# Sync-queue order of output stores and input loads in a hand-synchronised four-stage preact-conv and involution pipeline

A Trainium2 kernel in raw Bass, reviewed for correctness before it was run.

## The reference

~~~python
import numpy as np
import jax
import jax.numpy as jnp
def _softmax(x, axis=-1):
    return jax.nn.softmax(x, axis=axis)
def _gelu(x):
    return jax.nn.gelu(x, approximate=True)
def _silu(x):
    return jax.nn.silu(x)
def _sigmoid(x):
    return jax.nn.sigmoid(x)
def _layernorm(x, axis=-1, eps=1e-05):
    m = jnp.mean(x, axis=axis, keepdims=True)
    v = jnp.var(x, axis=axis, keepdims=True)
    return (x - m) / jnp.sqrt(v + eps)
def _scatter_add(tgt, idx, src, axis=0):
    return tgt.at[idx].add(src)
def _segment_sum(src, seg, n):
    return jax.ops.segment_sum(src, seg, n)
kernel_name = 'mk_conv_preact_d2_conv_nchw256_r4_2b1e96'
def setup_inputs(seed: int=0):
    np.random.seed(seed)
    _w = jnp.asarray
    def _rec_inputs():
        import jax
        import jax.numpy as jnp
        _gk = jax.random.key(seed)
        x = -0.0002091 + 1 * jax.random.normal(jax.random.fold_in(_gk, 1), (32, 64, 56, 56), jnp.float32)
        return x
    x = _rec_inputs()
    def _L0_conv_setup():
        import jax, jax.numpy as jnp
        import numpy as np
        from jax import lax
        EPS = 1e-05
        def _prelu(x, a):
            a = a[None, :, None, None]
            return jnp.where(x >= 0, x, a * x)
        def _bn(x, gamma, beta, mean, var):
            scale = (gamma / jnp.sqrt(var + EPS))[None, :, None, None]
            shift = (beta - gamma * mean / jnp.sqrt(var + EPS))[None, :, None, None]
            return x * scale + shift
        key = jax.random.key(seed)
        ks = jax.random.split(key, 13)
        B, C, H, W = (32, 64, 56, 56)
        O = 64
        return {'x': jax.random.normal(ks[0], (B, C, H, W), jnp.float32), 'dw_weight': jax.random.normal(ks[1], (C, 1, 3, 3), jnp.float32), 'prelu1_a': jax.random.uniform(ks[2], (C,), jnp.float32) * 0.25, 'bn1_gamma': jax.random.uniform(ks[3], (C,), jnp.float32) + 0.5, 'bn1_beta': jax.random.normal(ks[4], (C,), jnp.float32) * 0.1, 'bn1_mean': jax.random.normal(ks[5], (C,), jnp.float32) * 0.1, 'bn1_var': jax.random.uniform(ks[6], (C,), jnp.float32) + 0.5, 'pw_weight': jax.random.normal(ks[7], (O, C), jnp.float32), 'prelu2_a': jax.random.uniform(ks[8], (O,), jnp.float32) * 0.25, 'bn2_gamma': jax.random.uniform(ks[9], (O,), jnp.float32) + 0.5, 'bn2_beta': jax.random.normal(ks[10], (O,), jnp.float32) * 0.1, 'bn2_mean': jax.random.normal(ks[11], (O,), jnp.float32) * 0.1, 'bn2_var': jax.random.uniform(ks[12], (O,), jnp.float32) + 0.5}
    _L0_conv_all = _L0_conv_setup()
    _L0_conv_in = {k: v for k, v in _L0_conv_all.items() if k in ('dw_weight', 'prelu1_a', 'bn1_gamma', 'bn1_beta', 'bn1_mean', 'bn1_var', 'pw_weight', 'prelu2_a', 'bn2_gamma', 'bn2_beta', 'bn2_mean', 'bn2_var')}
    del _L0_conv_all
    def _L1_conv_setup():
        import jax, jax.numpy as jnp
        import numpy as np
        K = 3
        PAD = (K - 1) // 2
        def _extract_patches(x):
            B, C, H, Wd = x.shape
            xp = jnp.pad(x, ((0, 0), (0, 0), (PAD, PAD), (PAD, PAD)))
            patches = jnp.stack([xp[:, :, i:i + H, j:j + Wd] for i in range(K) for j in range(K)], axis=-1)
            return patches
        key = jax.random.key(seed)
        k1, k2, k3 = jax.random.split(key, 3)
        B, C, H, Wd = (4, 64, 32, 32)
        x = jax.random.normal(k1, (B, C, H, Wd), dtype=jnp.float32)
        W = jax.random.normal(k2, (C * K * K, C), dtype=jnp.float32) * (1.0 / np.sqrt(C))
        b = jax.random.normal(k3, (C * K * K,), dtype=jnp.float32) * 0.01
        return {'x': x, 'W': W, 'b': b}
    _L1_conv_all = _L1_conv_setup()
    _L1_conv_in = {k: v for k, v in _L1_conv_all.items() if k in ('W', 'b')}
    del _L1_conv_all
    return {'x': x, 'L0_conv_dw_weight': _L0_conv_in['dw_weight'], 'L0_conv_prelu1_a': _L0_conv_in['prelu1_a'], 'L0_conv_bn1_gamma': _L0_conv_in['bn1_gamma'], 'L0_conv_bn1_beta': _L0_conv_in['bn1_beta'], 'L0_conv_bn1_mean': _L0_conv_in['bn1_mean'], 'L0_conv_bn1_var': _L0_conv_in['bn1_var'], 'L0_conv_pw_weight': _L0_conv_in['pw_weight'], 'L0_conv_prelu2_a': _L0_conv_in['prelu2_a'], 'L0_conv_bn2_gamma': _L0_conv_in['bn2_gamma'], 'L0_conv_bn2_beta': _L0_conv_in['bn2_beta'], 'L0_conv_bn2_mean': _L0_conv_in['bn2_mean'], 'L0_conv_bn2_var': _L0_conv_in['bn2_var'], 'L1_conv_W': _L1_conv_in['W'], 'L1_conv_b': _L1_conv_in['b']}
def reference(x, L0_conv_dw_weight, L0_conv_prelu1_a, L0_conv_bn1_gamma, L0_conv_bn1_beta, L0_conv_bn1_mean, L0_conv_bn1_var, L0_conv_pw_weight, L0_conv_prelu2_a, L0_conv_bn2_gamma, L0_conv_bn2_beta, L0_conv_bn2_mean, L0_conv_bn2_var, L1_conv_W, L1_conv_b):
    import jax
    import jax.numpy as jnp
    def _L0_conv_ref(x, dw_weight, prelu1_a, bn1_gamma, bn1_beta, bn1_mean, bn1_var, pw_weight, prelu2_a, bn2_gamma, bn2_beta, bn2_mean, bn2_var):
        import jax, jax.numpy as jnp
        import numpy as np
        from jax import lax
        EPS = 1e-05
        def _prelu(x, a):
            a = a[None, :, None, None]
            return jnp.where(x >= 0, x, a * x)
        def _bn(x, gamma, beta, mean, var):
            scale = (gamma / jnp.sqrt(var + EPS))[None, :, None, None]
            shift = (beta - gamma * mean / jnp.sqrt(var + EPS))[None, :, None, None]
            return x * scale + shift
        C = x.shape[1]
        residual = x
        h = jnp.sign(x)
        h = jnp.sign(h)
        wd = jnp.sign(dw_weight)
        h = lax.conv_general_dilated(h, wd, window_strides=(1, 1), padding=((1, 1), (1, 1)), dimension_numbers=('NCHW', 'OIHW', 'NCHW'), feature_group_count=C)
        h = _prelu(h, prelu1_a)
        h = _bn(h, bn1_gamma, bn1_beta, bn1_mean, bn1_var)
        h = jnp.sign(h)
        wp = jnp.sign(pw_weight)
        h = jnp.einsum('bchw,oc->bohw', h, wp)
        h = _prelu(h, prelu2_a)
        h = _bn(h, bn2_gamma, bn2_beta, bn2_mean, bn2_var)
        return h + residual
    def _L1_conv_ref(x, W, b):
        import jax, jax.numpy as jnp
        import numpy as np
        K = 3
        PAD = (K - 1) // 2
        def _extract_patches(x):
            B, C, H, Wd = x.shape
            xp = jnp.pad(x, ((0, 0), (0, 0), (PAD, PAD), (PAD, PAD)))
            patches = jnp.stack([xp[:, :, i:i + H, j:j + Wd] for i in range(K) for j in range(K)], axis=-1)
            return patches
        B, C, H, Wd = x.shape
        filters = jnp.einsum('bchw,oc->bohw', x, W) + b[None, :, None, None]
        filters = filters.reshape(B, C, K * K, H, Wd).transpose(0, 1, 3, 4, 2)
        patches = _extract_patches(x)
        return jnp.sum(patches * filters, axis=-1)
    def _gn(v, G=32, eps=1e-05):
        B_, C_, H_, W_ = v.shape
        g = v.reshape(B_, G, C_ // G, H_, W_)
        m = jnp.mean(g, axis=(2, 3, 4), keepdims=True)
        s = jnp.var(g, axis=(2, 3, 4), keepdims=True)
        return ((g - m) / jnp.sqrt(s + eps)).reshape(v.shape)
    def _ln_c(v, eps=1e-06):
        m = jnp.mean(v, axis=1, keepdims=True)
        s = jnp.var(v, axis=1, keepdims=True)
        return (v - m) / jnp.sqrt(s + eps)
    def _ln_t(v, eps=1e-05):
        m = jnp.mean(v, axis=-1, keepdims=True)
        s = jnp.var(v, axis=-1, keepdims=True)
        return (v - m) / jnp.sqrt(s + eps)
    def _to_tokens(v):
        B_, C_, H_, W_ = v.shape
        return v.reshape(B_, C_, H_ * W_).transpose(0, 2, 1)
    def _from_tokens(t, like):
        B_, C_, H_, W_ = like.shape
        return t.transpose(0, 2, 1).reshape(B_, C_, H_, W_)
    x = x + _L0_conv_ref(_gn(x), L0_conv_dw_weight, L0_conv_prelu1_a, L0_conv_bn1_gamma, L0_conv_bn1_beta, L0_conv_bn1_mean, L0_conv_bn1_var, L0_conv_pw_weight, L0_conv_prelu2_a, L0_conv_bn2_gamma, L0_conv_bn2_beta, L0_conv_bn2_mean, L0_conv_bn2_var)
    x = x + _L1_conv_ref(_gn(x), L1_conv_W, L1_conv_b)
    return x
_drawn_inputs = setup_inputs
def setup_inputs(seed=0):
    import zlib
    import numpy as np
    out = dict(_drawn_inputs(seed))
    spreads = {}
    factors = {'L0_conv_bn2_beta': 3.037, 'L0_conv_bn2_mean': 3.323, 'L1_conv_b': 8.0}
    for name, (base, spread) in spreads.items():
        noise = np.random.default_rng([zlib.crc32(name.encode()), seed]).standard_normal(out[name].shape)
        drawn = base * np.exp(spread * noise) if base else spread * noise
        out[name] = jnp.asarray(drawn.astype(out[name].dtype))
    for name, factor in factors.items():
        out[name] = (out[name] * factor).astype(out[name].dtype)
    return out
~~~

## The kernel before

This version deadlocked:

~~~text
DeadlockException: Deadlock detected!
simulate(): machine quiescent with 21 timeline(s) still parked — deadlock:
  core 0 I-2481: parked on DeviceAcquire { device: Engine { engine: PE, component: WAIT_STAGE }, role: OTHER, parts: DeviceParts { mask: 65535, mode: 0 } }
  core 0 I-2481: parked on SemWait { wait: SyncWait { sync_type: semaphore, id: 157, ant_name: Some("prod_done"), wait_mode: sem_ge_reg, wait_value: None, wait_reg: Some("PE_tmp_2478") }, receive_overhead_ns: 29 }
  core 0 I-2482: parked on DeviceAcquire { device: Engine { engine: PE, component: WAIT_STAGE }, role: OTHER, parts: DeviceParts { mask: 65535, mode: 0 } }
  core 0 I-2483: parked on DeviceAcquire { device: Engine { engine: PE, component: WAIT_STAGE }, role: OTHER, parts: DeviceParts { mask: 65535, mode: 0 } }
  core 0 I-2484: parked on DeviceAcquire { device: Engine { engine: PE, component: WAIT_STAGE }, role: OTHER, parts: DeviceParts { mask: 65535, mode: 0 } }
  core 0 I-2485: parked on DeviceAcquire { device: Engine { engine: PE, component: WAIT_STAGE }, role: OTHER, parts: DeviceParts { mask: 65535, mode: 0 } }
  core 0 I-2486: parked on DeviceAcquire { device: Engine { engine: PE, component: WAIT_STAGE }, role: OTHER, parts: DeviceParts { mask: 65535, mode: 0 } }
  core 0 I-2487: parked on DeviceAcquire { device: Engine { engine: PE, component: WAIT_STAGE }, role: OTHER, parts: DeviceParts { mask: 65535, mode: 0 } }
[cut]
~~~

~~~python
from contextlib import ExitStack
import concourse.bass as bass
from concourse import mybir
F32 = mybir.dt.float32
BF16 = mybir.dt.bfloat16
FP16 = mybir.dt.float16
U32 = mybir.dt.uint32
ALU = mybir.AluOpType
ACT = mybir.ActivationFunctionType
AX = mybir.AxisListType
P = 128
RING = 4
EPS = 1e-5
G_SCALE = 2.0 ** 9
W_TOP = 2.0 ** 14
def preact_involution_kernel(nc, x, dw, a1, gam1, bet1, mu1, var1, pw, a2, gam2, bet2, mu2, var2, W, b, out):
    B, C, H, WD = x.shape
    KK = 9
    NPIX = H * WD
    TILES = B * C // P
    ROWS = 7
    CH = ROWS * WD
    CHUNKS = H // ROWS
    QUARTERS = CHUNKS // 2
    QP = 2 * CH
    QR = 2 * ROWS
    HP, WP = H + 2, WD + 2
    UNITS = QUARTERS * KK
    SLOTS = 3
    ADDS = 6
    N_GROUP = 2 * NPIX
    assert P == 2 * C and TILES % RING == 0 and UNITS % SLOTS == 0 and CH <= 512
    x_t = x.rearrange("(n s) c h w -> n (s c) (h w)", s=2)
    out_t = out.rearrange("(n s) c h w -> n (s c) (h w)", s=2)
    with ExitStack() as ctx:
        def sb(name, shape, dt):
            return ctx.enter_context(nc.sbuf_tensor(name, shape, dt))
        def sem(name):
            return ctx.enter_context(nc.semaphore(name))
        xb = sb("xb", [P, RING, NPIX], F32)
        signs = sb("signs", [P, HP, WP], BF16)
        q = sb("q", [P, 2, HP, WP], F32)
        g_hi = sb("g_hi", [P, NPIX], FP16)
        g_lo = sb("g_lo", [P, NPIX], FP16)
        stack = sb("stack", [P, 2, 2, NPIX], FP16)
        unused = sb("unused", [P, NPIX], BF16)
        ab = sb("ab", [P, 2, 2, CH], BF16)
        relu = sb("relu", [P, 2, CH], BF16)
        prod = sb("prod", [P, 2, KK, QP], F32)
        ob = sb("ob", [P, 2, QP], F32)
        st = sb("st", [P, RING, 16], F32)
        ident = sb("ident", [P, P], FP16)
        ident_bf = sb("ident_bf", [P, P], BF16)
        pw_k = sb("pw_k", [P, P], BF16)
        dw_diag = sb("dw_diag", [P, KK, P], BF16)
        pw_block = sb("pw_block", [P, P], BF16)
        pw_a = sb("pw_a", [P, P], BF16)
        pw_b = sb("pw_b", [P, P], BF16)
        w_hi = sb("w_hi", [P, KK, C], FP16)
        w_lo = sb("w_lo", [P, KK, C], FP16)
        bias = sb("bias", [P, KK], F32)
        prm = sb("prm", [P, 10], F32)
        col = sb("col", [P, 32], F32)
        minus_half = sb("minus_half", [P, 2], F32)
        st_bf = sb("st_bf", [P, 1], BF16)
        dws = sb("dws", [P, KK], F32)
        w_raw = prod[:, 0, 0, 0:KK * C]
        w_n = prod[:, 0, 1, 0:KK * C]
        dup_hi = prod[:, 0, 2, :].bitcast(FP16)[:, 0:KK * P].rearrange("p (k d i) -> p k d i", k=KK, d=2)
        dup_lo = prod[:, 0, 4, :].bitcast(FP16)[:, 0:KK * P].rearrange("p (k d i) -> p k d i", k=KK, d=2)
        pw_raw = prod[:, 0, 6, 0:C]
        dw_raw = prod[:, 0, 7, 0:KK]
        b_raw = prod[:, 0, 8, 0:KK]
        tap_ps = ctx.enter_context(nc.psum_tensor("tap_ps", [P, SLOTS, 2, 512], F32))
        dw_ps = ctx.enter_context(nc.psum_tensor("dw_ps", [P, 512], F32))
        pw_ps = ctx.enter_context(nc.psum_tensor("pw_ps", [P, 512], F32))
        A1, GAM1, BET1, MU1, VAR1, A2, GAM2, BET2, MU2, VAR2 = range(10)
        (RS1, RS2, S1, T1, S2, T2, SA, SG, TAU, NTAU, A_SC, A_BI, B_SC, B_BI, CL_A, CL_B, ST_T, C1, C2, NEG_K, Z_BI,
         WMAX, WPOW, WINV, G_UP, G_DOWN, WSC, TMP, VE1, VE2) = range(30)
        SUM0, SH0, NM0, SQ0, SHV0, VAR0, RP0, R0, ZS, ZB = range(10)
        SUM1, NM1, SQ1, RP1, QS, QB = range(10, 16)
        SHM = sb("shm", [P, RING, 4], F32)
        def c_(n):
            return col[:, n:n + 1]
        def p_(n):
            return prm[:, n:n + 1]
        params_in, weights_in = sem("params_in"), sem("weights_in")
        ident_ready, pads_ready, half_ready = sem("ident_ready"), sem("pads_ready"), sem("half_ready")
        pool_set, dve_set, act_set = sem("pool_set"), sem("dve_set"), sem("act_set")
        var_eps_ready, rs_ready, ab_bias_ready, signs_ready = sem("var_eps_ready"), sem("rs_ready"), sem("ab_bias_ready"), sem("signs_ready")
        dup_ready, w_turned, pw_turned, k_ready, pwk_ready = sem("dup_ready"), sem("w_turned"), sem("pw_turned"), sem("k_ready"), sem("pwk_ready")
        weights_ready, consts_ready, w_copied = sem("weights_ready"), sem("consts_ready"), sem("w_copied")
        x_loaded = [sem(f"x_loaded{i}") for i in range(RING)]
        sum0_done, nm0_done, sq0_done, var0_done, r0_done = sem("sum0_done"), sem("nm0_done"), sem("sq0_done"), sem("var0_done"), sem("r0_done")
        signs_done, z_done = sem("signs_done"), sem("z_done")
        sum1_done, nm1_done, sq1_done, var1_done, r1_done = sem("sum1_done"), sem("nm1_done"), sem("sq1_done"), sem("var1_done"), sem("r1_done")
        shuffled = [sem(f"shuffled{i}") for i in range(4)]
        pow0_done, pow1_done, r0_step, r1_step = sem("pow0_done"), sem("pow1_done"), sem("r0_step"), sem("r1_step")
        q_done = sem("q_done")
        hi_done, lo_done = sem("hi_done"), sem("lo_done")
        stacked = [sem("stacked0"), sem("stacked1")]
        dw_ready, ab_done, clamped, pw_ready, relu_done, y_done, x1_done = (
            sem("dw_ready"), sem("ab_done"), sem("clamped"), sem("pw_ready"), sem("relu_done"), sem("y_done"), sem("x1_done"))
        taps_ready, prod_done, added = sem("taps_ready"), sem("prod_done"), sem("added")
        dma_added = [sem(f"dma_added{i}") for i in range(3)]
        stored = [sem("stored0"), sem("stored1")]
        def wait(eng, s, value):
            if isinstance(value, int) and value <= 0:
                return
            eng.wait_ge(s, value)
        def wait_apart(eng, s, value):
            if not isinstance(value, int):
                value = eng.to_reg(value)
                eng.wait_ge(consts_ready, 1)
            wait(eng, s, value)
        class Tile:
            def __init__(self, h, off):
                self.h, self.off = h, off
                self.slot, self.par = off % RING, off % 2
            def count(self, per, plus=0):
                return self.h * (RING * per) + (self.off * per + plus)
            def rounds(self, per=16):
                return self.h * per + (self.off // RING + 1) * per
            def index(self):
                return self.h * RING + self.off
        def program(step, loop):
            def at(h, off, first, last):
                return Tile(h, off) if first <= off <= last else None
            for i in range(-3, 1):
                step(*(Tile(0, i + d) if i + d >= 0 else None for d in range(4)))
            with loop(0, (TILES - 4) // RING) as h:
                for off in range(1, 1 + RING):
                    step(*(Tile(h, off + d) for d in range(4)))
            for i in range(TILES - 3, TILES):
                step(*(Tile(0, i + d) if i + d < TILES else None for d in range(4)))
        def rows3(ap):
            return ap.rearrange("p (a b) -> p a b", b=WD)
        block = ctx.enter_context(nc.Block())
        @block.sync
        def _(sp):
            for half in range(2):
                lo, hi = half * C, half * C + C
                for n, v in enumerate((a1, gam1, bet1, mu1, var1, a2, gam2, bet2, mu2, var2)):
                    sp.dma_start(prm[lo:hi, n:n + 1], v.rearrange("(c a) -> c a", a=1)).then_inc(params_in, 16)
                sp.dma_start(w_raw[lo:hi, :].rearrange("c (k i) -> c k i", k=KK), W.rearrange("(c k) i -> c k i", k=KK)).then_inc(weights_in, 16)
                sp.dma_start(b_raw[lo:hi, :], b.rearrange("(c k) -> c k", k=KK)).then_inc(weights_in, 16)
                sp.dma_start(dw_raw[lo:hi, :], dw.rearrange("c a i j -> c (a i j)")).then_inc(weights_in, 16)
                sp.dma_start(pw_raw[lo:hi, :], pw).then_inc(weights_in, 16)
            def store(t, qq):
                wait_apart(sp, added, t.count(4 * ADDS, ADDS * (qq + 1)))
                sp.dma_start(out_t[bass.ds(t.index(), 1), :, qq * QP:(qq + 1) * QP].rearrange("a p n -> (a p) n"),
                             ob[:, qq % 2, :]).then_inc(stored[qq % 2], 16)
            def step(taps, mid, front, load):
                if load:
                    wait_apart(sp, added, load.count(4 * ADDS, -3 * 4 * ADDS))
                    sp.dma_start(xb[:, load.slot, :],
                                 x_t[bass.ds(load.index(), 1)].rearrange("a p n -> (a p) n")).then_inc(x_loaded[load.slot], 16)
                if taps:
                    if taps.h is not 0 or taps.off > 0:
                        before = Tile(taps.h, taps.off - 1)
                        store(before, 1)
                        store(before, 2)
                        store(before, 3)
                    store(taps, 0)
                if mid:
                    wait_apart(sp, taps_ready, mid.count(UNITS, -UNITS))
                    for half in range(2):
                        wait_apart(sp, lo_done, mid.count(2, half + 1))
                        a, z = half * NPIX // 2, (half + 1) * NPIX // 2
                        for s in range(2):
                            own = slice(s * C, s * C + C)
                            for dst, src in ((slice(0, C), g_hi), (slice(C, P), g_lo)):
                                sp.dma_start(stack[dst, mid.par, s, a:z], src[own, a:z]).then_inc(stacked[half], 16)
            program(step, sp.Fori)
            last = Tile(0, TILES - 1)
            for qq in range(1, QUARTERS):
                store(last, qq)
            for s in stored:
                sp.wait_ge(s, 16 * 2 * TILES)
        @block.gpsimd
        def _(pool):
            pool.memset(minus_half[:], -0.5).then_inc(pool_set, 1)
            pool.memset(ident[:], 0.0).then_inc(pool_set, 1)
            pool.memset(pw_block[:], 0.0).then_inc(half_ready, 1)
            pool.wait_ge(pool_set, 2)
            pool.affine_select(out=ident[:], in_=ident[:], compare_op=ALU.not_equal, fill=1.0, base=0,
                               pattern=[[-1, P]], channel_multiplier=1).then_inc(ident_ready, 1)
            pool.memset(signs[:], 0.0).then_inc(pads_ready, 1)
            pool.wait_ge(var_eps_ready, 1)
            pool.tensor_tensor(col[:, RS1:RS2 + 1], col[:, VE1:VE2 + 1], minus_half[:], ALU.pow).then_inc(rs_ready, 1)
            pool.memset(q[:], 0.0).then_inc(pads_ready, 1)
            pool.wait_ge(consts_ready, 1)
            def s_(t, n):
                return st[:, t.slot, n:n + 1]
            def rstd0(t):
                pool.wait_ge(var0_done, t.count(1, 1))
                pool.tensor_tensor(s_(t, RP0), s_(t, VAR0), minus_half[:, 0:1], ALU.pow).then_inc(pow0_done, 1)
                wait_apart(pool, pow0_done, t.count(1, 1))
                pool.tensor_scalar(s_(t, R0), s_(t, RP0), float(N_GROUP) ** 0.5, None, ALU.mult).then_inc(r0_step, 1)
                wait_apart(pool, r0_step, t.count(1, 1))
                pool.tensor_scalar(s_(t, ZS), s_(t, R0), 1.0, None, ALU.add)
                pool.tensor_scalar(s_(t, ZB), s_(t, NM0), s_(t, R0), c_(Z_BI), ALU.mult, ALU.add).then_inc(r0_done, 1)
            def rstd1(t):
                pool.wait_ge(var1_done, t.count(1, 1))
                pool.tensor_tensor(s_(t, RP1), SHM[:, t.slot, 2:3], minus_half[:, 0:1], ALU.pow).then_inc(pow1_done, 1)
                wait_apart(pool, pow1_done, t.count(1, 1))
                pool.tensor_scalar(s_(t, QS), s_(t, RP1), c_(G_DOWN), float(N_GROUP) ** 0.5, ALU.mult, ALU.mult).then_inc(r1_step, 1)
                wait_apart(pool, r1_step, t.count(1, 1))
                pool.tensor_scalar(s_(t, QB), s_(t, NM1), s_(t, QS), None, ALU.mult).then_inc(r1_done, 1)
            def add(dst, a, c):
                return pool.tensor_tensor(dst, a, c, ALU.add).then_inc(added, 1)
            def quarter(t, qq):
                b_ = qq % 2
                pr = [prod[:, b_, k, :] for k in range(KK)]
                done = t.count(4 * ADDS, ADDS * qq)
                for m in range(3):
                    wait_apart(pool, prod_done, t.count(UNITS, KK * qq + 2 * m + 2))
                    pool.dma_start(pr[2 * m], pr[2 * m + 1], accum_op=ALU.add).then_inc(dma_added[m], 16)
                pool.wait_ge(prod_done, t.count(UNITS, KK * qq + KK))
                add(pr[6], pr[6], pr[7])
                pool.wait_ge(added, done + 1)
                add(pr[6], pr[6], pr[8])
                for m in range(3):
                    pool.wait_ge(dma_added[m], t.count(16 * 4, 16 * (qq + 1)))
                add(pr[0], pr[0], pr[2])
                pool.wait_ge(added, done + 2)
                add(pr[4], pr[4], pr[6])
                pool.wait_ge(added, done + 4)
                add(pr[0], pr[0], pr[4])
                wait(pool, stored[b_], t.count(16 * 2, 16 * (qq // 2)))
                pool.wait_ge(added, done + 5)
                add(ob[:, b_, :], pr[0], xb[:, t.slot, qq * QP:(qq + 1) * QP])
            def step(taps, mid, front, load):
                for qq in range(QUARTERS):
                    if front and qq == R0_AT:
                        rstd0(front)
                    if mid and qq == R1_AT:
                        rstd1(mid)
                    if taps:
                        quarter(taps, qq)
            program(step, pool.Fori)
        @block.tensor
        def _(pe):
            pe.wait_ge(ident_ready, 1)
            pe.wait_ge(dup_ready, 1)
            wt = [tap_ps[:, n, 0, :].bitcast(FP16)[:, 0:KK * C].rearrange("p (k c) -> p k c", k=KK) for n in range(2)]
            for n, d in enumerate((dup_hi, dup_lo)):
                for k in range(KK):
                    last = pe.transpose(wt[n][:, k, :], d[0:C, k, :, :].rearrange("p d i -> p (d i)"), ident[0:C, 0:C])
            last.then_inc(w_turned, 1)
            pe.wait_ge(signs_ready, 2)
            pe.matmul(dw_ps[:, 0:P], pw_block[:], ident_bf[:], start=True, stop=True).then_inc(pw_turned, 1)
            pe.wait_ge(pwk_ready, 1)
            pe.wait_ge(act_set, 2)
            pe.matmul(pw_ps[:, 0:1], pw_k[:], st_bf[:], start=True, stop=True).then_inc(k_ready, 1)
            pe.wait_ge(consts_ready, 1)
            def unit(t, u):
                qq, k = divmod(u, KK)
                wait(pe, prod_done, t.count(UNITS, u + 1 - SLOTS))
                for half in range(2):
                    if u == half * UNITS // 2:
                        pe.wait_ge(stacked[half], t.count(64, 64))
                for j in range(2):
                    a = (2 * qq + j) * CH
                    for w in (w_hi, w_lo):
                        for s in range(2):
                            mm = pe.matmul(tap_ps[s * C:s * C + C, u % SLOTS, j, 0:CH], w[:, k, :],
                                           stack[:, t.par, s, a:a + CH], start=(w is w_hi), stop=(w is w_lo))
                mm.then_inc(taps_ready, 1)
            def depthwise(t, c):
                if c == 0:
                    pe.wait_ge(signs_done, t.count(1, 1))
                wait(pe, ab_done, t.count(CHUNKS, c))
                for k in range(KK):
                    dy, dx = divmod(k, 3)
                    mm = pe.matmul(rows3(dw_ps[:, 0:CH]), dw_diag[:, k, :],
                                   signs[:, c * ROWS + dy:c * ROWS + dy + ROWS, dx:dx + WD],
                                   start=(k == 0), stop=(k == KK - 1))
                mm.then_inc(dw_ready, 1)
            def pointwise(t, c):
                pe.wait_ge(clamped, t.count(CHUNKS, c + 1))
                wait(pe, y_done, t.count(CHUNKS, c))
                pe.matmul(pw_ps[:, 0:CH], pw_a[:], ab[:, c % 2, 0, :], start=True, stop=False)
                pe.matmul(pw_ps[:, 0:CH], pw_b[:], ab[:, c % 2, 1, :], start=False, stop=True).then_inc(pw_ready, 1)
            def step(taps, mid, front, load):
                for u in range(UNITS):
                    if taps:
                        unit(taps, u)
                    if mid and u < CHUNKS:
                        depthwise(mid, u)
                    if mid and 0 <= u - PW_AT < CHUNKS:
                        pointwise(mid, u - PW_AT)
            program(step, pe.Fori)
        @block.scalar
        def _(act):
            def acts(o, i, f, **kw):
                return nc.scalar.activation(o, i, f, **kw)
            act.wait_ge(weights_in, 16 * 8)
            act.wait_ge(half_ready, 1)
            acts(dws[:], dw_raw, ACT.Sign).then_inc(act_set, 1)
            acts(pw_block[0:C, 0:C], pw_raw[0:C, :], ACT.Sign)
            acts(pw_block[C:P, C:P], pw_raw[C:P, :], ACT.Sign).then_inc(signs_ready, 1)
            act.wait_ge(ab_bias_ready, 1)
            acts(c_(CL_A), c_(A_BI), ACT.Sign)
            acts(c_(CL_B), c_(B_BI), ACT.Sign)
            acts(st_bf[:], c_(T1), ACT.Sign).then_inc(act_set, 1)
            act.wait_ge(consts_ready, 1)
            act.wait_ge(pads_ready, 2)
            def s_(t, n):
                return st[:, t.slot, n:n + 1]
            def conv_act(t, c):
                act.wait_ge(dw_ready, t.count(CHUNKS, c + 1))
                wait(act, pw_ready, t.count(CHUNKS, c - 1))
                acts(ab[:, c % 2, 0, :], dw_ps[:, 0:CH], ACT.Sign, scale=c_(A_SC), bias=c_(A_BI))
                acts(ab[:, c % 2, 1, :], dw_ps[:, 0:CH], ACT.Sign, scale=c_(B_SC), bias=c_(B_BI)).then_inc(ab_done, 1)
            def relu_act(t, c):
                act.wait_ge(pw_ready, t.count(CHUNKS, c + 1))
                wait(act, x1_done, t.count(CHUNKS, c - 1))
                acts(relu[:, c % 2, :], pw_ps[:, 0:CH], ACT.Relu, bias=c_(NEG_K)).then_inc(relu_done, 1)
            def sum0(t):
                act.wait_ge(x_loaded[t.slot], t.rounds())
                wait(act, sq1_done, t.count(1, -1))
                acts(unused[:], xb[:, t.slot, :], ACT.Copy, scale=-1.0 / N_GROUP, accum_out=s_(t, SUM0)).then_inc(sum0_done, 1)
            def sum1(t, front):
                act.wait_ge(x1_done, t.count(CHUNKS, CHUNKS))
                if front:
                    act.wait_ge(sum0_done, front.count(1, 1))
                else:
                    act.wait_ge(sq1_done, t.count(1, 0))
                acts(unused[:], xb[:, t.slot, :], ACT.Copy, scale=-1.0 / N_GROUP, accum_out=s_(t, SUM1)).then_inc(sum1_done, 1)
            def square0(t):
                act.wait_ge(nm0_done, t.count(1, 1))
                wait(act, sum1_done, t.count(1, 0))
                acts(unused[:], xb[:, t.slot, :], ACT.Square, bias=s_(t, NM0), accum_out=s_(t, SQ0)).then_inc(sq0_done, 1)
            def square1(t, front):
                act.wait_ge(nm1_done, t.count(1, 1))
                if front:
                    act.wait_ge(sq0_done, front.count(1, 1))
                acts(unused[:], xb[:, t.slot, :], ACT.Square, bias=s_(t, NM1), accum_out=s_(t, SQ1)).then_inc(sq1_done, 1)
            def sign0(t):
                wait(act, dw_ready, t.count(CHUNKS))
                acts(signs[:, 1:1 + H, 1:1 + WD], rows3(xb[:, t.slot, :]), ACT.Sign, bias=s_(t, NM0)).then_inc(signs_done, 1)
            def affine0(t):
                act.wait_ge(r0_done, t.count(1, 1))
                acts(xb[:, t.slot, :], xb[:, t.slot, :], ACT.Identity, scale=s_(t, ZS), bias=s_(t, ZB)).then_inc(z_done, 1)
            def q_pass(t):
                act.wait_ge(r1_done, t.count(1, 1))
                wait(act, prod_done, t.count(UNITS, -UNITS))
                acts(q[:, t.par, 1:1 + H, 1:1 + WD], rows3(xb[:, t.slot, :]), ACT.Identity,
                     scale=s_(t, QS), bias=s_(t, QB)).then_inc(q_done, 1)
            def hi_pass(t):
                act.wait_ge(q_done, t.count(1, 1))
                for half in range(2):
                    wait(act, stacked[half], t.count(64))
                    a, z = half * H // 2, (half + 1) * H // 2
                    acts(rows3(g_hi[:])[:, a:z, :], q[:, t.par, 1 + a:1 + z, 1:1 + WD], ACT.Copy,
                         scale=c_(G_UP)).then_inc(hi_done, 1)
            def step(taps, mid, front, load):
                for u in range(CHUNKS + PW_AT):
                    if mid and u < CHUNKS:
                        conv_act(mid, u)
                    if mid and u >= PW_AT:
                        relu_act(mid, u - PW_AT)
                    if front and u == SUM0_AT:
                        sum0(front)
                if mid:
                    sum1(mid, front)
                if front:
                    square0(front)
                if mid:
                    square1(mid, front)
                if front:
                    sign0(front)
                if mid:
                    q_pass(mid)
                    hi_pass(mid)
                if front:
                    affine0(front)
            program(step, act.Fori)
        @block.vector
        def _(dve):
            v = nc.vector
            steps = [0]
            def then(ins):
                steps[0] += 1
                ins.then_inc(dve_set, 1)
                dve.wait_ge(dve_set, steps[0])
            dve.wait_ge(params_in, 16 * 20)
            v.tensor_scalar(c_(VE1), p_(VAR1), EPS, None, ALU.add)
            v.tensor_scalar(c_(VE2), p_(VAR2), EPS, None, ALU.add).then_inc(var_eps_ready, 1)
            dve.wait_ge(weights_in, 16 * 8)
            then(v.tensor_reduce(c_(WMAX), w_raw, AX.X, ALU.max, apply_absolute_value=True))
            then(v.tensor_scalar(c_(WMAX), c_(WMAX), 1e-28, None, ALU.max))
            then(v.tensor_scalar(c_(WPOW).bitcast(U32), c_(WMAX).bitcast(U32), 0x7F800000, None, ALU.bitwise_and))
            then(v.reciprocal(c_(WINV), c_(WPOW)))
            then(v.tensor_scalar(c_(WSC), c_(WINV), W_TOP, None, ALU.mult))
            then(v.tensor_scalar(c_(G_UP), c_(WINV), W_TOP * G_SCALE, None, ALU.mult))
            then(v.tensor_scalar(c_(G_DOWN), c_(WPOW), 1.0 / (W_TOP * G_SCALE), None, ALU.mult))
            then(v.tensor_scalar(bias[:], b_raw, c_(G_UP), None, ALU.mult))
            then(v.tensor_scalar(w_n, w_raw, c_(WSC), None, ALU.mult))
            w_n3 = w_n.rearrange("p (k i) -> p k i", k=KK)
            then(v.tensor_copy(dup_hi[:, :, 0, :], w_n3))
            then(v.tensor_copy(dup_hi[:, :, 1, :], dup_hi[:, :, 0, :]))
            then(v.tensor_tensor(dup_lo[:, :, 0, :], w_n3, dup_hi[:, :, 0, :], ALU.subtract))
            v.tensor_copy(dup_lo[:, :, 1, :], dup_lo[:, :, 0, :]).then_inc(dup_ready, 1)
            dve.wait_ge(rs_ready, 1)
            for g, be, mu, rs, s, t in ((GAM1, BET1, MU1, RS1, S1, T1), (GAM2, BET2, MU2, RS2, S2, T2)):
                then(v.tensor_tensor(c_(s), p_(g), c_(rs), ALU.mult))
                then(v.tensor_tensor(c_(TMP), c_(s), p_(mu), ALU.mult))
                then(v.tensor_tensor(c_(t), p_(be), c_(TMP), ALU.subtract))
            then(v.tensor_tensor(c_(SA), c_(S1), p_(A1), ALU.mult))
            then(v.tensor_scalar(c_(SG), c_(S1), 0.0, 2.0, ALU.is_ge, ALU.mult))
            then(v.tensor_scalar(c_(SG), c_(SG), -1.0, None, ALU.add))
            then(v.tensor_scalar(c_(NTAU), c_(SA), 0.0, -2.0, ALU.is_ge, ALU.mult))
            then(v.tensor_scalar(c_(NTAU), c_(NTAU), 1.0, None, ALU.add))
            then(v.tensor_tensor(c_(A_SC), c_(S1), c_(SG), ALU.mult))
            then(v.tensor_tensor(c_(A_BI), c_(T1), c_(SG), ALU.mult))
            then(v.tensor_tensor(c_(B_SC), c_(SA), c_(NTAU), ALU.mult))
            v.tensor_tensor(c_(B_BI), c_(T1), c_(NTAU), ALU.mult).then_inc(ab_bias_ready, 1)
            then(v.tensor_tensor(c_(C1), c_(S2), p_(A2), ALU.mult))
            then(v.tensor_tensor(c_(C2), c_(S2), c_(C1), ALU.subtract))
            dve.wait_ge(ident_ready, 1)
            v.tensor_copy(ident_bf[:], ident[:]).then_inc(signs_ready, 1)
            dve.wait_ge(act_set, 1)
            for k in range(KK):
                v.tensor_scalar(dw_diag[:, k, :], ident[:], dws[:, k:k + 1], None, ALU.mult)
            dve.wait_ge(w_turned, 1)
            for n, w in enumerate((w_hi, w_lo)):
                v.tensor_copy(w[:].rearrange("p k c -> p (k c)"), tap_ps[:, n, 0, :].bitcast(FP16)[:, 0:KK * C])
            dve.wait_ge(pw_turned, 1)
            v.tensor_copy(pw_k[:], dw_ps[:, 0:P]).then_inc(pwk_ready, 1)
            v.tensor_scalar(pw_a[:], dw_ps[:, 0:P], c_(SG), None, ALU.mult)
            v.tensor_scalar(pw_b[:], dw_ps[:, 0:P], c_(NTAU), None, ALU.mult)
            dve.wait_ge(k_ready, 1)
            then(v.tensor_scalar(c_(NEG_K), pw_ps[:, 0:1], -1.0, None, ALU.mult))
            then(v.tensor_tensor(c_(TMP), c_(NEG_K), c_(C1), ALU.mult))
            dve.wait_ge(act_set, 2)
            v.tensor_tensor(c_(Z_BI), c_(T2), c_(TMP), ALU.add).then_inc(consts_ready, 1)
            dve.wait_ge(consts_ready, 1)
            dve.wait_ge(pads_ready, 2)
            def s_(t, n):
                return st[:, t.slot, n:n + 1]
            PAIR = [i ^ 1 for i in range(32)]
            def pair_sum(t, src, tmp, shuf, dst, ready, done, extra):
                wait_apart(dve, ready, t.count(1, 1))
                v.stream_shuffle(tmp, src, PAIR).then_inc(shuf, 1)
                dve.wait_ge(shuf, t.count(1, 1))
                v.tensor_scalar(dst, src, tmp, extra, ALU.add, ALU.add).then_inc(done, 1)
            def mean0(t):
                pair_sum(t, s_(t, SUM0), s_(t, SH0), shuffled[0], s_(t, NM0), sum0_done, nm0_done, 0.0)
            def var0(t):
                pair_sum(t, s_(t, SQ0), s_(t, SHV0), shuffled[1], s_(t, VAR0), sq0_done, var0_done, EPS * N_GROUP)
            def mean1(t):
                pair_sum(t, s_(t, SUM1), SHM[:, t.slot, 0:1], shuffled[2], s_(t, NM1), sum1_done, nm1_done, 0.0)
            def var1(t):
                pair_sum(t, s_(t, SQ1), SHM[:, t.slot, 1:2], shuffled[3], SHM[:, t.slot, 2:3], sq1_done, var1_done, EPS * N_GROUP)
            def clamp(t, c):
                dve.wait_ge(ab_done, t.count(CHUNKS, c + 1))
                v.tensor_scalar(ab[:, c % 2, 0, :], ab[:, c % 2, 0, :], c_(CL_A), None, ALU.max)
                v.tensor_scalar(ab[:, c % 2, 1, :], ab[:, c % 2, 1, :], c_(CL_B), None, ALU.max).then_inc(clamped, 1)
            def x1_linear(t, c):
                if c == 0:
                    dve.wait_ge(z_done, t.count(1, 1))
                dve.wait_ge(relu_done, t.count(CHUNKS, c + 1))
                xc = xb[:, t.slot, c * CH:(c + 1) * CH]
                v.scalar_tensor_tensor(xc, pw_ps[:, 0:CH], c_(C1), xc, ALU.mult, ALU.add).then_inc(y_done, 1)
            def x1_relu(t, c):
                dve.wait_ge(y_done, t.count(CHUNKS, c + 1))
                xc = xb[:, t.slot, c * CH:(c + 1) * CH]
                v.scalar_tensor_tensor(xc, relu[:, c % 2, :], c_(C2), xc, ALU.mult, ALU.add).then_inc(x1_done, 1)
            def low(t, half):
                dve.wait_ge(hi_done, t.count(2, half + 1))
                wait(dve, stacked[half], t.count(64))
                a, z = half * H // 2, (half + 1) * H // 2
                v.scalar_tensor_tensor(rows3(g_lo[:])[:, a:z, :], q[:, t.par, 1 + a:1 + z, 1:1 + WD], c_(G_UP),
                                       rows3(g_hi[:])[:, a:z, :], ALU.mult, ALU.subtract).then_inc(lo_done, 1)
            FREED = {7: 1, 8: 2, 1: 3, 2: 3, 3: 3, 5: 3, 6: 4, 4: 5, 0: 6}
            def product(t, u):
                qq, k = divmod(u, KK)
                dy, dx = divmod(k, 3)
                if u == 0:
                    dve.wait_ge(q_done, t.count(1, 1))
                wait(dve, added, t.count(4 * ADDS, ADDS * (qq - 2) + FREED[k]))
                dve.wait_ge(taps_ready, t.count(UNITS, u + 1))
                r = qq * QR + dy
                v.scalar_tensor_tensor(
                    prod[:, qq % 2, k, :].rearrange("p (j a b) -> p j a b", j=2, b=WD),
                    tap_ps[:, u % SLOTS, :, 0:CH].rearrange("p j (a b) -> p j a b", b=WD), bias[:, k:k + 1],
                    q[:, t.par, r:r + QR, dx:dx + WD].rearrange("p (j a) b -> p j a b", j=2),
                    ALU.add, ALU.mult).then_inc(prod_done, 1)
            def step(taps, mid, front, load):
                for u in range(UNITS):
                    if mid and 0 <= u - CLAMP_AT < CHUNKS:
                        clamp(mid, u - CLAMP_AT)
                    if mid and 0 <= u - X1_AT < CHUNKS:
                        x1_linear(mid, u - X1_AT)
                    if taps:
                        product(taps, u)
                    if mid and 0 <= u - X1_AT < CHUNKS:
                        x1_relu(mid, u - X1_AT)
                    for at, who, what in ((MEAN1_AT, mid, mean1), (VAR1_AT, mid, var1), (MEAN0_AT, front, mean0),
                                          (VAR0_AT, front, var0)):
                        if u == at and who:
                            what(who)
                    for half in range(2):
                        if mid and u == LOW_AT[half]:
                            low(mid, half)
            program(step, dve.Fori)
PW_AT = 2
CLAMP_AT = 1
X1_AT = 3
SUM0_AT = 4
MEAN0_AT = 7
MEAN1_AT = 14
VAR0_AT = 17
VAR1_AT = 20
R0_AT = 1
R1_AT = 1
LOW_AT = (31, 33)
_INS = ["x", "L0_conv_dw_weight", "L0_conv_prelu1_a", "L0_conv_bn1_gamma", "L0_conv_bn1_beta", "L0_conv_bn1_mean",
        "L0_conv_bn1_var", "L0_conv_pw_weight", "L0_conv_prelu2_a", "L0_conv_bn2_gamma", "L0_conv_bn2_beta",
        "L0_conv_bn2_mean", "L0_conv_bn2_var", "L1_conv_W", "L1_conv_b"]
def kernel(**inputs):
    import numpy as _np
    import concourse.bacc as _bacc
    from concourse import mybir as _mybir
    from concourse.bass_utils import run_bass_kernel_spmd as _run
    nc = _bacc.Bacc("TRN2", target_bir_lowering=False, num_devices=1)
    arrays, args = {}, []
    for name in _INS:
        a = _np.ascontiguousarray(inputs[name])
        arrays[f"in_{name}_dram"] = a
        args.append(nc.dram_tensor(f"in_{name}_dram", a.shape, _mybir.dt.from_np(a.dtype), kind="ExternalInput").ap())
    shape = inputs["x"].shape
    args.append(nc.dram_tensor("out_0_dram", shape, _mybir.dt.from_np(_np.dtype("float32")), kind="ExternalOutput").ap())
    preact_involution_kernel(nc, *args)
    r = _run(nc, [arrays], core_ids=[0])
    return r.results[0]["out_0_dram"]
~~~

## The change

The kernel streams 16 two-sample tiles through load, group-norm/sign, binary-conv and involution stages, with four ring slots and hand-placed semaphores. The change moves the stores of the previous tile's quarters 1 to 3 ahead of the load that reuses that tile's `xb` slot. The load waits for all 24 adds of the previous tile, and the last of those adds needs quarter 1 already stored, so the stores must be issued first. The first-tile test now uses `isinstance` instead of an identity comparison with 0.

~~~diff
--- before.py
+++ after.py
@@ -150,18 +150,19 @@
                 wait_apart(sp, added, t.count(4 * ADDS, ADDS * (qq + 1)))
                 sp.dma_start(out_t[bass.ds(t.index(), 1), :, qq * QP:(qq + 1) * QP].rearrange("a p n -> (a p) n"),
                              ob[:, qq % 2, :]).then_inc(stored[qq % 2], 16)
             def step(taps, mid, front, load):
+                if taps:
+                    if not isinstance(taps.h, int) or taps.off > 0:
+                        before = Tile(taps.h, taps.off - 1)
+                        store(before, 1)
+                        store(before, 2)
+                        store(before, 3)
                 if load:
                     wait_apart(sp, added, load.count(4 * ADDS, -3 * 4 * ADDS))
                     sp.dma_start(xb[:, load.slot, :],
                                  x_t[bass.ds(load.index(), 1)].rearrange("a p n -> (a p) n")).then_inc(x_loaded[load.slot], 16)
                 if taps:
-                    if taps.h is not 0 or taps.off > 0:
-                        before = Tile(taps.h, taps.off - 1)
-                        store(before, 1)
-                        store(before, 2)
-                        store(before, 3)
                     store(taps, 0)
                 if mid:
                     wait_apart(sp, taps_ready, mid.count(UNITS, -UNITS))
                     for half in range(2):
~~~

## The check

The check is the build for the chip, then a run in the instruction-level simulator with its race detector on. The run must end, and the outputs must be finite and agree with the reference within bounds. The ways it can end:

A. it passes
B. a data race: two accesses to the same memory (SBUF, PSUM or DRAM) that nothing orders, a PSUM bank conflict among them
C. a semaphore race: a wait that different increments can meet, or an increment or clear that is not ordered with a wait and can change what the wait sees
D. deadlock or hang: instructions wait on each other for ever, whether the build finds the cycle, the simulator stops, or the run times out
E. NaN or inf turns up in an output or on the way
F. wrong values: finite, but they differ from the reference by more than the check allows
G. a read of memory that was never written or still holds another tile's data, or an access out of bounds
H. the build refuses the kernel: no space, an operand or instruction that the hardware rules do not allow, or a check of the builder such as low-precision accumulation
I. the chip stops the program with an error

## The review, before the run

**Old cycle.** At step i, load i+3 waits for `added >= 24*i`, all of tile i-1. Quarter 3 of tile i-1 needs `stored[1]` from `store(i-1, 1)`, which stood behind that load. Now the stores come first. At step 1:
- `store(0,1)` waits for 12, already reached.
- `store(0,2)` waits for 18. Quarter 2 needs `stored[0] >= 16`, from `store(0,0)`.
- `store(0,3)` waits for 24, which the first store lets Pool reach.
- Load 4 then waits for 24.

**Other cycles.** `stack` for tile i+1 waits for `low` at DVE u=31 and 33. Products there need at most quarter 1 of tile i (`ADDS*(qq-2)+FREED[k]` ≤ 12). Quarter 1's `ob` write needs only `store(i-1,3)`, issued earlier. `rstd1` before quarter 1 needs DVE u=20, whose products need only quarter 0. No cycle remains. The whole program issues 32 stores per parity, matching `16 * 2 * TILES` = 512.

**First-tile test.** Every loop tile has off ≥ 1, so only Tile(0,0) skips the stores.

**Buffers.**
- `xb`: the load follows every add of the slot's former tile; `q_pass` is ordered earlier through `q_done` and `prod_done`.
- `ob`: `stored[b_]` at 32t+16*(qq//2) guards each rewrite, so one store per semaphore is in flight.
- `prod`: `FREED` matches the add order; slots 1, 3 and 5 are freed by add 3, after all three `dma_added` waits.
- `stack`: rewritten after `taps_ready >= 36*(t-1)`, when same-parity tile t-2 is consumed. Four DMAs give the 64 per half.
- `g_hi`, `g_lo`, `q`, `signs`, `ab`, `relu`: each has a matching reuse wait, including across tiles.
- PSUM: six tap banks, unit u waits for product u-3. `dw_ps` and `pw_ps` pass serially between engines. The s=0 and s=1 groups occupy different quadrants, so by the Trainium skill's page "PSUM — Partial Sum Buffer" their starts do not clear each other.

**First block numerics.** The A/B sign split, K correction, C1/C2 form of PReLU and `ZS = 1 + R0` reproduce the reference. The bf16 values are small exact integers.

**Involution scales: least trust.** Let ws = W_TOP/WPOW and gs = G_SCALE = 512.
- Weights use `WSC` = ws.
- `G_UP` = ws\*gs and `G_DOWN` = 1/(ws\*gs).
- `QS` includes `c_(G_DOWN)`, so q = gn/(ws\*gs).
- `hi_pass` uses `scale=c_(G_UP)` and `low` uses the same factor, so g_hi + g_lo = gn. The factor 512 is absent.
- The taps are therefore ws\*F, where F is the bias-free filter, while `bias` is ws\*gs\*b.
- `product` computes (ws\*F + ws\*gs\*b) \* gn/(ws\*gs) = (F/512 + b)\*gn. The reference needs (F + b)\*gn.

No other line supplies the 512. Transposes and copies into `w_hi`/`w_lo` do not scale, and neither do the stacking DMAs. For g to equal gs\*gn, the factor from q would have to be ws\*gs², but `bias` needs ws\*gs, so the one column `G_UP` cannot serve both.

F has standard deviation near 1 (64 terms, weights of 1/8) and b near 0.08. Nine terms should contribute roughly 3 rms, and the kernel yields about 0.24. Almost the whole second block is missing from the output, far beyond rounding. The values stay finite.

The earlier run stopped before any output could be compared, so it says nothing against this. The diff removes the deadlock and exposes the comparison.

A 0.07, B 0.06, C 0.03, D 0.05, E 0.01, F 0.74, G 0.01, H 0.02, I 0.01

Forecast: F.

## The result

The version gave wrong values.

~~~text
output 0 (32, 64, 56, 56): relative error 4.150e-01 (under 2e-2 is asked for); farthest at (13, 52, 19, 30): 24.399436950683594 for -14.045072555541992
~~~

## The repair

A later version passed the same check. Against the failing version:

~~~diff
--- before.py
+++ after.py
@@ -76,7 +76,7 @@
         pw_ps = ctx.enter_context(nc.psum_tensor("pw_ps", [P, 512], F32))
         A1, GAM1, BET1, MU1, VAR1, A2, GAM2, BET2, MU2, VAR2 = range(10)
         (RS1, RS2, S1, T1, S2, T2, SA, SG, TAU, NTAU, A_SC, A_BI, B_SC, B_BI, CL_A, CL_B, ST_T, C1, C2, NEG_K, Z_BI,
-         WMAX, WPOW, WINV, G_UP, G_DOWN, WSC, TMP, VE1, VE2) = range(30)
+         WMAX, WPOW, WINV, F_UP, G_UP, G_DOWN, WSC, TMP, VE1, VE2) = range(31)
         SUM0, SH0, NM0, SQ0, SHV0, VAR0, RP0, R0, ZS, ZB = range(10)
         SUM1, NM1, SQ1, RP1, QS, QB = range(10, 16)
         SHM = sb("shm", [P, RING, 4], F32)
@@ -395,9 +395,10 @@
             then(v.tensor_scalar(c_(WPOW).bitcast(U32), c_(WMAX).bitcast(U32), 0x7F800000, None, ALU.bitwise_and))
             then(v.reciprocal(c_(WINV), c_(WPOW)))
             then(v.tensor_scalar(c_(WSC), c_(WINV), W_TOP, None, ALU.mult))
-            then(v.tensor_scalar(c_(G_UP), c_(WINV), W_TOP * G_SCALE, None, ALU.mult))
+            then(v.tensor_scalar(c_(F_UP), c_(WINV), W_TOP * G_SCALE, None, ALU.mult))
+            then(v.tensor_scalar(c_(G_UP), c_(WINV), W_TOP * G_SCALE * G_SCALE, None, ALU.mult))
             then(v.tensor_scalar(c_(G_DOWN), c_(WPOW), 1.0 / (W_TOP * G_SCALE), None, ALU.mult))
-            then(v.tensor_scalar(bias[:], b_raw, c_(G_UP), None, ALU.mult))
+            then(v.tensor_scalar(bias[:], b_raw, c_(F_UP), None, ALU.mult))
             then(v.tensor_scalar(w_n, w_raw, c_(WSC), None, ALU.mult))
             w_n3 = w_n.rearrange("p (k i) -> p k i", k=KK)
             then(v.tensor_copy(dup_hi[:, :, 0, :], w_n3))
~~~

## Which parts matter

Each of these was run through the same check:

- only the part of the repair at lines 79 to 79 (from `WMAX, WPOW, WINV, G_UP, G_DOWN, WSC, TMP, VE1, VE2) = range(30)`) of the failing version: gave wrong values, as before

## Why

The fault is a power-of-two scale, `G_SCALE`, that divides `q` but is missing from the filter term that `q` multiplies. It lies in the set-up constants on the vector engine, not in the reordered stores and loads. The diff removed the deadlock, the run reached the comparison, and the comparison showed an error that was already in the earlier version.

Write ws for `W_TOP`/WPOW and gs for `G_SCALE`, which is 512. The failing version computes these quantities:

- `then(v.tensor_scalar(c_(WSC), c_(WINV), W_TOP, None, ALU.mult))` scales the weights by ws.
- `c_(G_DOWN)` is 1/(ws\*gs). It enters `QS`, so `q` holds gn/(ws\*gs), where gn is the normalised input of the second block.
- `then(v.tensor_scalar(c_(G_UP), c_(WINV), W_TOP * G_SCALE, None, ALU.mult))` gives ws\*gs. `hi_pass` and `low` multiply `q` by it, so `g_hi` + `g_lo` equals plain gn.
- The matmul of those weights with that operand leaves ws\*F in the taps, where F is the bias-free filter.
- `then(v.tensor_scalar(bias[:], b_raw, c_(G_UP), None, ALU.mult))` gives ws\*gs\*b.

`product` adds the bias to the tap and multiplies by `q`. The result is (ws\*F + ws\*gs\*b) \* gn/(ws\*gs), which is (F/512 + b)\*gn. The reference wants (F + b)\*gn. The bias part comes out right and the filter part is 512 times too small, so the output is nearly the first block's result with only the bias part of the involution added. That fits a finite result with relative error 4.150e-01 against a bound of 2e-2.

The repair splits the two roles of `G_UP`. `F_UP` keeps ws\*gs and scales the bias. `G_UP` becomes ws\*gs\*gs, so `g_hi` + `g_lo` equals gs\*gn and the taps hold ws\*gs\*F. Then (ws\*gs\*F + ws\*gs\*b) \* gn/(ws\*gs) is exactly (F + b)\*gn. This cures the arithmetic and silences nothing; the later version passed.

The tuple line only reserves a column for `F_UP` and moves later names up by one. Run alone it gave wrong values as before, as expected, since nothing yet uses `F_UP` and `G_UP` keeps its value. It is still needed, because the other lines use that name. `col` has 32 columns, so 31 names fit, and `VE1`, `VE2` stay adjacent for the two-column read.

The two value changes were not run apart. By the arithmetic, raising `G_UP` while the bias still uses it would give (F + 512\*b)\*gn, and moving the bias to `F_UP` without raising `G_UP` would change nothing. A `G_SCALE` of 1.0 would also balance the failing version's formula (not run), with `g_lo` at a smaller magnitude in fp16 than in the repaired version.

The evidence does not derive the exact figure 4.150e-01 or the farthest element, and does not show an intermediate value. That the pass followed from a repair confined to these constants is what ties them to the error.

## On a chip

Yes: the wrong factor lies in the constants the kernel computes and multiplies by, so a chip would apply the same wrong factor, and a finite wrong factor raises no error. This rests on the code; no run on a chip is shown.

## The review in hindsight

The forecast was right, and the repair changes the very column the review blamed. The deciding step was to follow one scale from `WSC` and `G_DOWN` through `hi_pass`, `low`, the taps and `product`, and to compare the final factor on F with the one on b. The sentence "the one column `G_UP` cannot serve both" is what the repair acts on: `F_UP` for the bias, ws\*gs² for `G_UP`.

The size estimate was looser than its tone. "Nine terms should contribute roughly 3 rms" takes the channels as independent and each of unit variance, while the group norm fixes the variance only over a pair of channels. The farthest element differs by about 38, which that estimate neither predicts nor excludes. The verdict needed only the weaker point that the filter part is well over 2 percent of the output, since a factor of 512 removes nearly all of that part.

The ordering trace also held up: the run ended and the tool named neither a race nor a deadlock.

## What to carry to other kernels

When a kernel carries range scales through several tensors, write each tensor as its true value times a symbolic factor and check that all terms of a sum have the same factor before they are added. A single scale column used both to restore an operand and to scale a bias deserves that check first. When a change only removes a deadlock, review the whole kernel's arithmetic too, because the earlier run never reached a comparison.
